# A change to a kernel

A Trainium2 kernel in raw Bass. Each change is traced through the code before it is run; then its result is given, and at the end why.

## The inputs

From the reference program:

~~~python
kernel_name = 'mk_gnn_ffn_d2_gnn_r8_2027c5'
~~~

The reference program's inputs, by name, type and shape:

~~~text
x: float32 [1250, 512]
src: int32 [41250]
dst: int32 [41250]
L0_gnn_wc: float32 [512, 512]
L0_gnn_wn: float32 [512, 512]
L0_gnn_bias: float32 [512]
L0_ffn_ln_g: float32 [512]
L0_ffn_ln_b: float32 [512]
L0_ffn_Wq: float32 [512, 512]
L0_ffn_Wk: float32 [512, 512]
L0_ffn_Wv: float32 [512, 512]
L0_ffn_Wo: float32 [512, 512]
L0_ffn_qn_g: float32 [64]
L0_ffn_kn_g: float32 [64]
L0_ffn_gate_W: float32 [512, 8]
L0_ffn_gate_b: float32 [8]
L0_ffn_W1: float32 [8, 512, 256]
L0_ffn_b1: float32 [8, 256]
L0_ffn_W2: float32 [8, 256, 512]
L0_ffn_b2: float32 [8, 512]
L1_gnn_W_self: float32 [512, 512]
L1_gnn_W_neigh: float32 [512, 512]
L1_gnn_bias: float32 [512]
L1_gnn_gamma: float32 [512]
L1_gnn_beta: float32 [512]
L1_ffn_pos_w: float32 [512, 1, 3]
L1_ffn_pos_b: float32 [512]
L1_ffn_qkv_w: float32 [1536, 512]
L1_ffn_qkv_b: float32 [1536]
L1_ffn_wo_w: float32 [512, 512]
L1_ffn_wo_b: float32 [512]
~~~

## The kernel

This version passes the check below. Parts that the changes do not touch are left out, as marked.

~~~python
from contextlib import ExitStack
import concourse.bass as bass
from concourse import mybir
F32 = mybir.dt.float32
F16 = mybir.dt.float16
F32R = mybir.dt.float32r
I32 = mybir.dt.int32
ALU = mybir.AluOpType
ACT = mybir.ActivationFunctionType
AX_X = mybir.AxisListType.X
P = 128
N = 1250
NT = (N + P - 1) // P
NP = NT * P
TAIL = N - (NT - 1) * P
D = 512
KD = D // P
# ... lines 18 to 22 left out
EG = (ET + P - 1) // P
# ... lines 24 to 26 left out
WIN = 32
# ... lines 28 to 31 left out
TOP = 229344
EX = 8
FF = 256
FB = EX * FF // P
EPS = 1e-5
L2_EPS = 1e-12
MASKED = -1e30
TAKEN = -3e38
CH = 320
NCH = NP // CH
BANK = 512
def pieces(n, most=BANK):
    return [(a, min(most, n - a)) for a in range(0, n, most)]
class Stage:
    def __init__(self, nc, m, ctx, name):
# ... lines 47 to 53 stand in the diff
        return self.ctx.enter_context(self.nc.psum_tensor(f"{self.name}_{name}", shape, F32))
def load_consts(nc, m, io):
    with ExitStack() as ctx:
        s = Stage(nc, m, ctx, "ld")
        (s_zeroed, s_nodes, s_made, s_small) = s.signals(
            "zeroed nodes made small")
        ruler_i = s.sb("ruler_i", [P, NP], I32)
        block = ctx.enter_context(nc.Block())
        @block.sync
        def _(sp):
            x = io["x"]
            sp.wait_ge(s_zeroed, 1)
            sp.dma_start(m.X[0:TAIL, NT - 1, :], x[(NT - 1) * P:N, :]).then_inc(s_nodes, 16)
            for a in (0, 3, 6):
                sp.dma_start(m.X[:, a:a + 3, :], x[a * P:(a + 3) * P, :].rearrange("(t p) d -> p t d", p=P)
                             ).then_inc(s_nodes, 16)
            sp.wait_ge(s_nodes, 64)
        @block.scalar
        def _(act):
            for vec, name in ((m.bias0, "L0_gnn_bias"), (m.bias1, "L1_gnn_bias"), (m.gamma1, "L1_gnn_gamma"),
                              (m.beta1, "L1_gnn_beta"), (m.wo_b, "L1_ffn_wo_b")):
                act.dma_start(vec[:, :], io[name].rearrange("(a d) -> a d", a=1).broadcast_to([P, D])
                              ).then_inc(s_small, 16)
            act.dma_start(m.v_b[:, :], io["L1_ffn_qkv_b"][2 * D:3 * D].rearrange("(a d) -> a d", a=1)
                          .broadcast_to([P, D])).then_inc(s_small, 16)
            act.wait_ge(s_small, 96)
        @block.gpsimd
        def _(pool):
            pool.memset(m.identf[:, :], 0.0).then_inc(s_made, 1)
            pool.memset(m.causal[:, :], 0.0).then_inc(s_made, 1)
            pool.memset(m.padded[:, :], 0.0).then_inc(s_made, 1)
            pool.memset(m.eps[:, 0:1], EPS).then_inc(s_made, 1)
            pool.memset(m.eps[:, 1:2], L2_EPS).then_inc(s_made, 1)
            pool.memset(m.ones[:, :], 1.0).then_inc(s_made, 1)
            pool.iota(ruler_i[:, :], [[1, NP]], base=0, channel_multiplier=0).then_inc(s_made, 1)
# ... lines 89 to 97 left out
        def _(dve):
            dve.memset(m.X[:, NT - 1, :], 0.0).then_inc(s_zeroed, 1)
            dve.wait_ge(s_made, 10)
            dve.tensor_copy(m.ruler[:, :], ruler_i[:, :])
            dve.tensor_copy(m.ident16[:, :], m.identf[:, :])
            for t in range(NT):
                if t == 0:
                    dve.wait_ge(s_nodes, 64)
                dve.bn_stats(m.stats[:, t, :], m.X[:, t, :])
def norm_scales(nc, m, twice=False):
    with ExitStack() as ctx:
        s = Stage(nc, m, ctx, "ns")
        (s_step, s_root) = s.signals(
            "step root")
        tmp = s.sb("tmp", [P, 3, NT])
        block = ctx.enter_context(nc.Block())
        @block.scalar
        def _(act):
            act.wait_ge(s_step, NT)
            act.activation(tmp[:, 0, :], m.mv[:, :, 1], ACT.Sqrt, bias=m.eps[:, 0:1]).then_inc(s_root, 1)
            if twice:
                act.wait_ge(s_step, NT + 3)
                act.activation(tmp[:, 2, :], tmp[:, 1, :], ACT.Sqrt, bias=m.eps[:, 0:1]).then_inc(s_root, 1)
        @block.vector
        def _(dve):
            for t in range(NT):
                dve.bn_aggr(m.mv[:, t, :], m.stats[:, t, :]).then_inc(s_step, 1)
            dve.wait_ge(s_root, 1)
            dve.reciprocal(m.scale[:, :], tmp[:, 0, :]).then_inc(s_step, 1)
            n = NT + 1
            dve.wait_ge(s_step, n)
            if twice:
                dve.tensor_tensor(tmp[:, 1, :], m.mv[:, :, 1], m.scale[:, :], ALU.mult).then_inc(s_step, 1)
                dve.wait_ge(s_step, n + 1)
                dve.tensor_tensor(tmp[:, 1, :], tmp[:, 1, :], m.scale[:, :], ALU.mult).then_inc(s_step, 1)
                dve.wait_ge(s_root, 2)
                dve.reciprocal(tmp[:, 2, :], tmp[:, 2, :]).then_inc(s_step, 1)
                dve.wait_ge(s_step, n + 3)
                dve.tensor_tensor(m.scale[:, :], m.scale[:, :], tmp[:, 2, :], ALU.mult).then_inc(s_step, 1)
# ... lines 137 to 142 left out
def count_edges(nc, m, io, ahead):
    NC = -(-N // CD)
    CW = CD * NT
    def spans(t):
        lo, hi = window(t), window(t) + WIN
# ... lines 148 to 155 left out
    with ExitStack() as ctx:
        s = Stage(nc, m, ctx, "ce")
        (s_blank, s_edges, s_tiles, s_base, s_split, s_flag, s_turned, s_cols, s_lined, s_flagged, s_onehot, s_used,
         s_closed, s_drained, s_flipped, s_kept, s_shift) = s.signals(
            "blank edges tiles base split flag turned cols lined flagged onehot used closed drained flipped kept "
            "shift")
        raw = s.sb("raw", [P, 2, EG, P], I32)
        part = s.sb("part", [P, 2, EG, P], I32)
# ... lines 164 to 176 left out
        block = ctx.enter_context(nc.Block())
# ... lines 178 to 181 left out
        def _(sp):
            sp.wait_ge(s_blank, 2)
            for n, name in enumerate(("src", "dst")):
                e = io[name]
                for g in range(EG):
                    rows = min(P, full - g * P)
# ... lines 188 to 191 left out
            for dst, src in ahead[1]:
                sp.dma_start(dst, src).then_inc(ahead[0], 16)
            sp.wait_ge(ahead[0], 16 * len(ahead[1]))
        @block.gpsimd
        def _(pool):
            pool.iota(tile_i[:, :], [[P, EG]], base=0, channel_multiplier=1).then_inc(s_tiles, 1)
            pool.memset(m.AT[:, :, NC * CD:NP], 0.0).then_inc(s_tiles, 1)
        @block.vector
        def _(dve):
            dve.memset(raw[:, 0, :, :], AWAY).then_inc(s_blank, 1)
            dve.memset(raw[:, 1, :, :], N - 1).then_inc(s_blank, 1)
# ... lines 203 to 321 left out
        def _(act):
            for c in range(NC):
                act.wait_ge(s_closed, c + 1)
                act.copy(m.AT[:, :, c * CD:(c + 1) * CD], ps_c[:, c % CHUNKS, 0:CW].rearrange("p (d a) -> p a d", a=NT)
                         ).then_inc(s_drained, 1)
                for j in whole(c):
                    act.wait_ge(s_flipped, j + 1)
                    act.activation(m.A[:, j, :], ps_f[:, 0:NP], ACT.Copy, accum_out=m.deg_d[:, j:j + 1]
                                   ).then_inc(s_kept, 1)
def node_rows(nc, m, xn, hi, lo):
    with ExitStack() as ctx:
        s = Stage(nc, m, ctx, "nr")
        (s_rows, s_high) = s.signals(
            "rows high")
        block = ctx.enter_context(nc.Block())
        @block.scalar
        def _(act):
            for t in range(NT):
                act.activation(xn[:, t, :], m.X[:, t, :], ACT.Identity, bias=m.shift[:, t:t + 1],
                               scale=m.scale[:, t:t + 1]).then_inc(s_rows, 1)
        @block.vector
        def _(dve):
            for t in range(NT):
                dve.wait_ge(s_rows, t + 1)
                dve.tensor_copy(hi[:, t, :], xn[:, t, :]).then_inc(s_high, 1)
        @block.gpsimd
        def _(pool):
            for t in range(NT):
                pool.wait_ge(s_high, t + 1)
                pool.tensor_tensor(lo[:, t, :], xn[:, t, :], hi[:, t, :], ALU.subtract)
def aggregate(nc, m, hi, lo, adj, agg, sums=None, spill=None):
    with ExitStack() as ctx:
        s = Stage(nc, m, ctx, "ag")
        (s_summed, s_kept_v, s_kept_a, s_spilled) = s.signals(
            "summed kept_v kept_a spilled")
        ps = s.psum("ps", [P, KD, BANK])
        block = ctx.enter_context(nc.Block())
        @block.sync
        def _(sp):
            if spill is not None:
                sp.dma_start(spill[:, :], m.AT[:, :, :].rearrange("p a d -> p (a d)")).then_inc(s_spilled, 16)
                sp.wait_ge(s_spilled, 16)
        @block.tensor
        def _(pe):
            with pe.Fori(0, NCH) as c:
                for f in range(KD):
                    pe.wait_ge(s_kept_a if f % 2 else s_kept_v, 2 * c + 1)
                    for t in range(NT):
                        for part in (hi, lo):
                            mm = pe.matmul(ps[:, f, 0:CH], part[:, t, f * P:(f + 1) * P],
                                           adj[:, t, bass.ts(c, CH)],
                                           start=(t == 0 and part is hi), stop=(t == NT - 1 and part is lo))
                    mm.then_inc(s_summed, 1)
        @block.vector
        def _(dve):
            for opened in (s_kept_v,):
                dve.sem_inc(opened, 1)
            if sums is not None:
                for a in range(NT):
                    dve.tensor_reduce(sums[:, a:a + 1], m.AT[:, a, :], AX_X, ALU.add)
            with dve.Fori(0, NCH) as c:
                for f in (0, 2):
                    dve.wait_ge(s_summed, KD * c + f + 1)
                    dve.tensor_copy(agg[:, f, bass.ts(c, CH)], ps[:, f, 0:CH]).then_inc(s_kept_v, 1)
        @block.scalar
        def _(act):
            for opened in (s_kept_a,):
                act.sem_inc(opened, 1)
            with act.Fori(0, NCH) as c:
                for f in (1, 3):
                    act.wait_ge(s_summed, KD * c + f + 1)
                    act.copy(agg[:, f, bass.ts(c, CH)], ps[:, f, 0:CH]).then_inc(s_kept_a, 1)
def graph_rows(nc, m, xn, agg, w_own, w_near, deg, bias, affine=None):
    with ExitStack() as ctx:
# ... lines 396 to 400 left out
        near = s.sb("near", [P, 2, KD, P])
        xt = s.sb("xt", [P, 2, KD, P])
        hsum = s.sb("hsum", [P, 2, D])
        st = s.sb("st", [P, 2, 6])
        mv = s.sb("mvh", [P, 2, 2])
        sc = s.sb("sc", [P, 2, 3])
        inv = s.sb("inv", [P, NT])
        ps_t = s.psum("ps_t", [P, 2, KD, P])
        ps_n = s.psum("ps_n", [P, 2, BANK])
        ps_o = s.psum("ps_o", [P, 2, BANK])
        block = ctx.enter_context(nc.Block())
        @block.gpsimd
        def _(pool):
            with pool.Fori(0, NT // 2) as i:
                for u in range(2):
                    pool.wait_ge(s_free_t, 2 * i + 1)
                    pool.tensor_copy(xs[:, u, :], xn[:, bass.ds(2 * i + u, 1), :]).then_inc(s_rows_in, 1)
        @block.scalar
        def _(act):
            with act.Fori(0, NT // 2) as i:
                for u in range(2):
                    t = 2 * i + u
                    act.wait_ge(s_near_done, 2 * i + 1)
                    act.copy(near[:, u, :, :], agg[:, :, bass.ts(t, P)]).then_inc(s_near_in, 1)
                    if affine:
                        act.wait_ge(s_step, 9 * t + 4)
                        act.activation(sc[:, u, 0:1], mv[:, u, 1:2], ACT.Sqrt, bias=m.eps[:, 0:1]
                                       ).then_inc(s_root, 1)
# ... lines 429 to 497 left out
def turn_weights(nc, m, raws, outs):
    with ExitStack() as ctx:
        s = Stage(nc, m, ctx, "tw")
        (s_turned, s_kept) = s.signals(
            "turned kept")
        ps = s.psum("ps", [P, 2, KD, P])
        block = ctx.enter_context(nc.Block())
        work = [(raw, out, b) for raw, out in zip(raws, outs) for b in range(raw.shape[1])]
        @block.tensor
        def _(pe):
            for n, (raw, out, b) in enumerate(work):
                if n >= 2:
                    pe.wait_ge(s_kept, n - 1)
                for k in range(KD):
                    mm = pe.transpose(ps[:, n % 2, k, :], raw[:, b, k * P:(k + 1) * P], m.identf[:, :])
                mm.then_inc(s_turned, 1)
        @block.vector
        def _(dve):
            for n, (raw, out, b) in enumerate(work):
                dve.wait_ge(s_turned, n + 1)
                dve.tensor_copy(out[:, :, b * P:(b + 1) * P], ps[:, n % 2, :, :]).then_inc(s_kept, 1)
# ... lines 519 to 522 left out
def causal_layer(nc, m, io, space, wqkv, gains, QO, KT, V, ahead):
    TN = H * NT
    HTS = VLAG + 2
    def width(t):
        return min((t + 1) * P, N)
    groups, before = [], [0]
# ... lines 529 to 540 left out
    with ExitStack() as ctx:
# ... lines 542 to 550 left out
        ht = space("ht", 61440 + 4096, [P, HTS, KD, P])
# ... lines 552 to 562 left out
        inv = space("inv", 147712, [P, TN])
        banks = s.psum("banks", [P, 8, BANK])
        block = ctx.enter_context(nc.Block())
# ... lines 566 to 573 left out
        def ps_t(q):
# ... lines 575 to 578 left out
        def turned(n):
# ... lines 580 to 635 left out
        def _(pe):
# ... lines 637 to 706 left out
            def weigh(v):
# ... lines 708 to 718 left out
                for k in range(max(ts) + 1):
                    rows = min(P, N - k * P)
# ... lines 721 to 734 left out
        def _(act):
            def normed(t):
                if t >= 2:
                    act.wait_ge(s_turned_x, t - 1)
                act.activation(hn[:, t % 2, :], m.X[:, t, :], ACT.Identity, bias=m.shift[:, t:t + 1],
                               scale=m.scale[:, t:t + 1]).then_inc(s_rows, 1)
            def squares(t, n):
                act.wait_ge(s_k_ps if n else s_q_ps, t + 1)
                if t:
                    act.wait_ge(s_summed, 2 * (t - 1) + n + 1)
                act.activation(sq[:, n, :], ps_qk(t, n), ACT.Square).then_inc(s_sq, 1)
            def keep_qk(t, n):
                act.wait_ge(s_qk_turned, 2 * t + n + 1)
                act.activation((KT if n else QO)[:, :, t * P:(t + 1) * P], ps_r(n), ACT.Copy,
                               scale=gains[:, 2 * KD + n:2 * KD + n + 1]).then_inc(s_qk_kept, 1)
            def root(t):
                act.wait_ge(s_summed, 2 * t + 2)
                if t:
                    act.wait_ge(s_inv, t)
                act.activation(ss[:, 1, :, :], ss[:, 0, :, :], ACT.Sqrt, bias=m.eps[:, 1:2]).then_inc(s_root, 1)
            def keep_v(t):
                act.wait_ge(s_v_ps, t + 1)
                act.copy(V[:, t, :], ps_v).then_inc(s_v_kept, 1)
# ... lines 758 to 776 left out
            def exponentials(n):
                w = width(SEQ[n % NT])
                act.wait_ge(s_maxed, n + 1)
                if n >= 4:
                    act.wait_ge(s_turned, before[n - 3])
                act.activation(exps(n)[:, 0:w], logits(n)[:, 0:w], ACT.Exp, bias=negm[:, n:n + 1],
                               accum_out=rsum[:, n:n + 1]).then_inc(s_exp, 1)
            def keep(n):
                for g, (a, w) in enumerate(groups[n]):
                    q = before[n] + g
                    if kept_by[q] == "act":
                        act.wait_ge(s_turned, q + 1)
                        w = -(-w // P) * P
                        act.copy(turned(n)[:, a:a + w], ps_t(q)[:, 0:w]).then_inc(s_kept_a, 1)
# ... lines 791 to 804 left out
        def _(dve):
            def scale_cols(t):
# ... lines 807 to 812 left out
                ins.then_inc(s_cols, 1)
            def sums(t, n):
                dve.wait_ge(s_sq, 2 * t + n + 1)
                if t and n == 0:
                    dve.wait_ge(s_root, t)
                dve.tensor_reduce(ss[:, 0, n, :], sq[:, n, :].rearrange("p (h d) -> p h d", h=H), AX_X, ALU.add
                                  ).then_inc(s_summed, 1)
            def unit(t):
                dve.wait_ge(s_root, t + 1)
                dve.reciprocal(ss[:, 2, :, :], ss[:, 1, :, :]).then_inc(s_inv, 1)
                dve.wait_ge(s_inv, t + 1)
# ... lines 824 to 830 left out
            dve.tensor_scalar(gains[:, 2 * KD + 1:2 * KD + 2], gains[:, 2 * KD + 1:2 * KD + 2], float(DH) ** 0.5,
                              None, ALU.mult).then_inc(s_gained, 1)
# ... lines 833 to 844 left out
            def largest(n):
                t = SEQ[n % NT]
                w = width(t)
                own = logits(n)[:, t * P:w]
                dve.wait_ge(s_scored, n + 1)
                dve.tensor_tensor(own, own, m.causal[:, 0:w - t * P], ALU.add).then_inc(s_masked, 1)
# ... lines 851 to 853 left out
            def invert(n):
                dve.wait_ge(s_exp, n + 1)
                dve.reciprocal(inv[:, n:n + 1], rsum[:, n:n + 1]).then_inc(s_inverse, 1)
# ... lines 857 to 861 left out
            def keep(n):
                for g, (a, w) in enumerate(groups[n]):
                    q = before[n] + g
                    if kept_by[q] == "dve":
                        dve.wait_ge(s_turned, q + 1)
                        dve.tensor_copy(turned(n)[:, a:a + w], ps_t(q)[:, 0:w]).then_inc(s_kept_d, 1)
            def keep_o(v):
                n = pairs[v][1]
                h, t = n // NT, SEQ[n % NT]
                dve.wait_ge(s_weighed, v + 1)
                dve.tensor_copy(QO[(h % 2) * DH:(h % 2 + 1) * DH, h // 2, t * P:(t + 1) * P], ps_o[DH:P, :]
                                ).then_inc(s_o_d, 1)
            for n in range(TN + LAG + 1):
                if n < TN:
                    largest(n)
                if 0 <= n - 1 < TN:
                    invert(n - 1)
                    if (n - 1) % 2 == 0:
                        normalise(n - 1)
                if n - LAG - 1 in pair_of:
# ... lines 882 to 888 stand in the diff
    def tiles(G):
        a, w = GROUPS[G]
        return range(a // P, (a + w + P - 1) // P)
    def rows(t):
        return P if t < NT - 1 else TAIL
    h_use, x_use = {}, {}
    for G in range(NG):
        if G == 0:
            for f in range(KD):
                h_use["own", 0, f] = len(h_use)
        for e in range(EX):
            for j in range(2):
                h_use["w1", G, e, j] = len(h_use)
            if G + 1 < NG:
# ... lines 903 to 910 left out
    with ExitStack() as ctx:
# ... lines 912 to 918 left out
        gx = space("gx", 147136, [P, 2, 4, EX])
        gs = space("gs", 147392, [P, 3, NT])
        gt = space("gt", 147520, [EX, BANK])
        ps_h = s.psum("ps_h", [P, HB, BANK])
        ps_x = s.psum("ps_x", [P, XB, BANK])
        ps_g = s.psum("ps_g", [P, BANK])
        block = ctx.enter_context(nc.Block())
        def h_bank(u):
            return ps_h[:, u % HB, :]
        def x_bank(v):
            return ps_x[:, v % XB, :]
        @block.sync
        def _(sp):
            w2_rows = io["L0_ffn_W2"].rearrange("e (b p) n -> p (e b) n", p=P)
# ... lines 933 to 939 stand in the diff
                if u >= HB:
                    pe.wait_ge(s_h_free, u - HB + 1)
            def open_x(v):
                if v >= XB:
                    pe.wait_ge(s_x_free, v - XB + 1)
            def own(G, f):
                u = h_use["own", G, f]
                a, w = GROUPS[G]
                open_h(u)
                for k in range(KD):
                    mm = pe.matmul(h_bank(u)[:, 0:w], wo[:, k, f * P:(f + 1) * P], QO[:, k, a:a + w],
                                   start=(k == 0), stop=(k == KD - 1))
                mm.then_inc(s_h_ps, 1)
            def logits(G):
                pe.wait_ge(s_h_free, h_use["own", G, KD - 1] + 1)
# ... lines 955 to 962 left out
            def w1_of(G, e):
                a, w = GROUPS[G]
                pe.wait_ge(s_h_free, h_use["own", G, KD - 1] + 1)
# ... lines 966 to 985 left out
            def w2_of(G, e):
                if G == 0 and e == 0:
                    pe.wait_ge(s_w2, 64)
                pe.wait_ge(s_h_free, h_use["w1", G, e, 1] + 1)
# ... lines 990 to 996 left out
            pe.wait_ge(s_early, early_done)
# ... lines 998 to 1018 left out
        def _(act):
            def keep(G, u, to):
                w = GROUPS[G][1]
                act.wait_ge(s_h_ps, u + 1)
                act.copy(to[:, 0:w], h_bank(u)[:, 0:w]).then_inc(s_h_free, 1)
            def keep_own(G, f):
                if G >= 2:
                    act.wait_ge(s_h_ps, h_use["w1", G - 2, EX - 1, 1] + 1)
                keep(G, h_use["own", G, f], yt[:, G % 2, f, :])
# ... lines 1028 to 1031 left out
            def gelu(G, e):
# ... lines 1033 to 1037 left out
                for j in range(2):
# ... lines 1039 to 1041 left out
                    act.activation(hid[:, n % HIDS, j, 0:w], h_bank(u)[:, 0:w], ACT.Gelu_apprx_tanh,
                                   bias=b1[:, f:f + 1]).then_inc(s_h_free, 1)
            act.wait_ge(s_early, early_done)
# ... lines 1045 to 1056 left out
        def _(dve):
            def gates(G):
# ... lines 1059 to 1062 left out
                most, total, inv = (gs[:, n, t0:t0 + nr] for n in range(3))
# ... lines 1064 to 1069 left out
                dve.tensor_reduce(total, gx[:, 1, 0:nr, :], AX_X, ALU.add).then_inc(s_step, 1)
                dve.wait_ge(s_step, 3 * G + 2)
                dve.reciprocal(inv, total).then_inc(s_step, 1)
                dve.wait_ge(s_step, 3 * G + 3)
                dve.tensor_tensor(g[:, t0:t0 + nr, :], gx[:, 1, 0:nr, :], inv.unsqueeze(2).broadcast_to([P, nr, EX]),
                                  ALU.mult).then_inc(s_gate, 1)
            def gate_rows(G):
                w = GROUPS[G][1]
                dve.wait_ge(s_gate_t, G + 1)
                if G:
                    dve.wait_ge(s_x_ps, x_use["b2", tiles(G - 1)[-1]] + 1)
                dve.tensor_copy(gt[:, 0:w], ps_g[0:EX, 0:w]).then_inc(s_gate_row, 1)
            def add(G, e):
                for t in tiles(G):
# ... lines 1084 to 1087 left out
                    if e == "b2":
                        dve.tensor_tensor(x_t, x_t, x_bank(v)[0:n, :], ALU.add).then_inc(s_x_free, 1)
# ... lines 1090 to 1105 left out
def conv_cols(nc, m, io, ct):
    with ExitStack() as ctx:
        s = Stage(nc, m, ctx, "cv")
        (s_small, s_rows, s_turned, s_cols, s_edge, s_mid, s_step) = s.signals(
            "small rows turned cols edge mid step")
# ... lines 1111 to 1113 left out
        ps_t = s.psum("ps_t", [P, 2, KD, P])
        block = ctx.enter_context(nc.Block())
        @block.sync
        def _(sp):
            sp.dma_start(taps[:, :, 0:3], io["L1_ffn_pos_w"].rearrange("(k p) a c -> p k (a c)", p=P)
                         ).then_inc(s_small, 16)
            sp.dma_start(taps[:, :, 3:4], io["L1_ffn_pos_b"].rearrange("(k p a) -> p k a", p=P, a=1)
                         ).then_inc(s_small, 16)
            sp.wait_ge(s_small, 32)
        @block.tensor
        def _(pe):
            for opened in (s_turned,):
                pe.sem_inc(opened, 1)
            with pe.Fori(0, NT // 2) as i:
                for u in range(2):
                    pe.wait_ge(s_rows, 2 * i + u + 1)
                    pe.wait_ge(s_cols, 2 * i + 1)
                    for k in range(KD):
                        mm = pe.transpose(ps_t[:, u, k, :], zn[:, u, k * P:(k + 1) * P], m.identf[:, :])
                    mm.then_inc(s_turned, 1)
        @block.scalar
        def _(act):
            with act.Fori(0, NT // 2) as i:
                for u in range(2):
                    t = 2 * i + u
                    act.wait_ge(s_turned, 2 * i + 1)
                    act.activation(zn[:, u, :], m.X[:, bass.ds(t, 1), :], ACT.Identity,
                                   bias=m.shift[:, bass.ds(t, 1)], scale=m.scale[:, bass.ds(t, 1)]
# ... lines 1142 to 1144 left out
            for k in range(KD):
                act.activation(ct[:, k, :], z[:, k, 1:NP + 1], ACT.Identity, scale=taps[:, k, 1:2],
                               bias=taps[:, k, 3:4]).then_inc(s_mid, 1)
# ... lines 1148 to 1168 left out
def top_qkv(nc, m, io, ct, wt, QO, KT, V):
    with ExitStack() as ctx:
# ... lines 1171 to 1177 left out
        block = ctx.enter_context(nc.Block())
        scale = float(D) ** -0.5
        @block.sync
        def _(sp):
            sp.dma_start(qb[:, :], io["L1_ffn_qkv_b"][0:2 * D].rearrange("(k p) -> p k", p=P)).then_inc(s_small, 16)
            sp.wait_ge(s_small, 16)
# ... lines 1184 to 1204 left out
        def _(act):
            with act.Fori(0, NT // 2) as i:
                for u in range(2):
                    t = 2 * i + u
                    act.wait_ge(s_v_ps, 2 * i + 1)
                    act.copy(cs[:, u, :, :], ct[:, :, bass.ts(t, P)]).then_inc(s_cut, 1)
# ... lines 1211 to 1227 left out
def top_attention(nc, m, QO, KT, V, wo, out):
    TN = H * NT
    LEFT, EXS, TOPS = 2, 3, 4
    groups = pieces(NP)
    NG = len(groups)
    RC = NP
    with ExitStack() as ctx:
# ... lines 1235 to 1253 left out
        inv = s.sb("inv", [P, TN])
        ps_s = [s.psum(f"ps_s{b}", [P, 3, BANK]) for b in range(2)]
        ps_t = s.psum("ps_t", [P, BANK])
        ps_o = s.psum("ps_o", [P, BANK])
        block = ctx.enter_context(nc.Block())
# ... lines 1259 to 1265 left out
        def _(sp):
# ... lines 1267 to 1277 left out
            for t in range(NT):
                rows = P if t < NT - 1 else TAIL
# ... lines 1280 to 1283 left out
        def _(pool):
# ... lines 1285 to 1308 left out
            def subtract(n):
# ... lines 1310 to 1326 left out
            for n in range(TN + 4):
# ... lines 1328 to 1333 left out
                hi, step = (n + 8) // NT, (n + 8) % NT
# ... lines 1335 to 1340 left out
        def _(pe):
# ... lines 1342 to 1352 left out
            def spread(n):
                pe.wait_ge(s_inv, n // 2 + 1)
                return pe.matmul(ps_t[:, 2 * P:3 * P], inv[:, n:n + 1].broadcast_to([P, P]), m.identf[:, :],
                                 start=True, stop=True)
            def turn(n, g):
# ... lines 1358 to 1367 left out
                mm.then_inc(s_turned, 1)
# ... lines 1369 to 1410 left out
            spread(TN - 1).then_inc(s_turned, 1)
# ... lines 1412 to 1414 left out
        def _(act):
            def exponentials(n):
                act.wait_ge(s_read, n + 1)
                act.wait_ge(s_negm, n + 1)
                if n >= EXS:
                    act.wait_ge(s_turned, NG * (n - EXS + 1))
                act.activation(ex[:, n % EXS, 0:N], logits(n)[:, 0:N], ACT.Exp, bias=negm[:, n:n + 1]
                               ).then_inc(s_exp, 1)
            def rest(n):
                act.wait_ge(s_topped, n + 1)
                lf = left[:, n % LEFT, :]
                act.activation(lf, lf, ACT.Exp, bias=negm[:, n:n + 1]).then_inc(s_rest, 1)
# ... lines 1427 to 1430 left out
            def keep(n, g):
                act.wait_ge(s_turned, NG * n + g + 1)
                if g == 0 and n >= 2:
                    act.wait_ge(s_weighed, n - 1)
                a, w = groups[g]
                if g == NG - 1 and n:
                    w += P
                    if n >= 3:
                        act.wait_ge(s_normed, n - 2)
                act.copy(pt[:, n % 2, a:a + w], ps_t[:, 0:w]).then_inc(s_kept, 1)
            def drain(n):
# ... lines 1442 to 1446 left out
                act.copy(ot[r, n % 2, :], ps_o[r, 0:P]).then_inc(s_drained, 1)
# ... lines 1448 to 1462 left out
            act.wait_ge(s_turned, NG * TN + 1)
            act.wait_ge(s_normed, TN - 2)
            act.copy(pt[:, TN % 2, RC:RC + P], ps_t[:, 2 * P:3 * P]).then_inc(s_kept, 1)
        @block.vector
        def _(dve):
# ... lines 1468 to 1477 left out
                dve.wait_ge(s_read, n + 1)
                dve.max(m8[:, n % TOPS, 8:16], lf).then_inc(s_max2, 1)
                dve.wait_ge(s_max2, n + 1)
                dve.match_replace(lf, m8[:, n % TOPS, 8:16], lf, TAKEN).then_inc(s_topped, 1)
            def invert(j):
                dve.wait_ge(s_sum, 2 * j + 2)
                dve.reciprocal(inv[:, 2 * j:2 * j + 2], rsum[:, 2 * j:2 * j + 2]).then_inc(s_inv, 1)
            for n in range(TN):
                largest(n)
                if n >= 2 and n % 2 == 0:
                    invert(n // 2 - 1)
            invert(TN // 2 - 1)
            for t in range(NT):
                x_t = m.X[:, t, :]
# ... lines 1492 to 1497 stand in the diff
        block = ctx.enter_context(nc.Block())
        @block.sync
        def _(sp):
            for dst, src in pairs:
                sp.dma_start(dst, src).then_inc(done, 16)
            sp.wait_ge(done, 16 * len(pairs))
def rows_of(w):
    return w.rearrange("(k p) n -> p k n", p=P)
class Memory:
    def __init__(self, nc, ctx):
        def sb(name, shape, dt=F32):
            return ctx.enter_context(nc.sbuf_tensor(name, shape, dt))
        self.stages = 0
        self.X = sb("X", [P, NT, D])
        self.identf = sb("identf", [P, P])
        self.ident16 = sb("ident16", [P, P], F16)
        self.ruler = sb("ruler", [P, NP], F16)
        self.causal = sb("causal", [P, P])
        self.ones = sb("ones", [P, P])
        self.padded = sb("padded", [P, NT])
        self.eps = sb("eps", [P, 2])
        self.stats = sb("stats", [P, NT, 6])
        self.mv = sb("mv", [P, NT, 2])
        self.scale = sb("scale", [P, NT])
        self.shift = sb("shift", [P, NT])
        self.deg_s = sb("deg_s", [P, NT])
        self.deg_d = sb("deg_d", [P, NT])
        self.bias0, self.bias1, self.gamma1, self.beta1, self.wo_b, self.v_b = (
            sb(name, [P, D]) for name in ("bias0", "bias1", "gamma1", "beta1", "wo_b", "v_b"))
def build(nc, io, out):
    with ExitStack() as whole, nc.allow_non_contiguous_dma(reason="vectors of a few hundred elements"):
        m = Memory(nc, whole)
        floor = TOP - nc.sbuf_bytes_remaining
        def space(name, at, shape, dt=F32):
            return nc.alloc_sbuf_tensor_at(name, shape, dt, offset=floor + at)
        at_kept = nc.dram_tensor("at_kept", (P, NT * NP), F16).ap()
# ... lines 1534 to 1536 left out
        with ExitStack() as ctx:
            m.AT = ctx.enter_context(nc.sbuf_tensor("AT", [P, NT, NP], F16))
            m.A = ctx.enter_context(nc.sbuf_tensor("A", [P, NT, NP], F16))
            wc = ctx.enter_context(nc.sbuf_tensor("wc", [P, KD, D], F32))
            wn = ctx.enter_context(nc.sbuf_tensor("wn", [P, KD, D], F32))
            w_in = ctx.enter_context(nc.semaphore("g0_in"))
            early = [(wc[:, :, :], rows_of(io["L0_gnn_wc"])), (wn[:, :, :], rows_of(io["L0_gnn_wn"]))]
            early += [(wqkv[:, n, :, :], rows_of(io[name])) for n, name in enumerate(("L0_ffn_Wq", "L0_ffn_Wk",
                                                                                     "L0_ffn_Wv"))]
            early += [(gains[:, c:c + KD], io[name].rearrange("(k p) -> p k", p=P))
                      for c, name in ((0, "L0_ffn_ln_g"), (KD, "L0_ffn_ln_b"))]
            early += [(gains[half * DH:(half + 1) * DH, c:c + 1], io[name].rearrange("(p a) -> p a", a=1))
                      for c, name in ((2 * KD, "L0_ffn_qn_g"), (2 * KD + 1, "L0_ffn_kn_g")) for half in range(2)]
            count_edges(nc, m, io, (w_in, early))
            graph_layer(nc, m, m.A, m.deg_s, wc, wn, m.bias0, sums=m.deg_s, spill=at_kept)
        QO = space("QO", 0, [P, KD, NP])
        KT = space("KT", 20480, [P, KD, NP])
        V = space("V", 40960, [P, NT, D])
        wo = space("wo0", 128000, [P, KD, D])
        gw = space("gw", 136192, [P, KD, EX])
        gb = space("gb", 136320, [1, EX])
        b1 = space("b1", 136352, [P, FB])
        b2 = space("b2", 136416, [EX, D])
# ... lines 1560 to 1566 stand in the diff
                     (gb[:, :], io["L0_ffn_gate_b"].rearrange("(a e) -> a e", a=1)),
                     (b1[:, :], io["L0_ffn_b1"].rearrange("e (b p) -> p (e b)", p=P)),
                     (b2[:, :], io["L0_ffn_b2"])]
# ... lines 1570 to 1591 stand in the diff
                    raw = r.enter_context(nc.sbuf_tensor("raw_q", [P, 4 * KD, D], F32))
                    load(nc, "f1", [(raw[:, 0:3 * KD, :], rows_of(io["L1_ffn_qkv_w"])),
                                    (raw[:, 3 * KD:4 * KD, :], rows_of(io["L1_ffn_wo_w"]))])
                    turn_weights(nc, m, [raw[:, 0:3 * KD, :], raw[:, 3 * KD:4 * KD, :]], [wt, wo])
                ct = pre.enter_context(nc.sbuf_tensor("ct", [P, KD, NP], F32))
                conv_cols(nc, m, io, ct)
                top_qkv(nc, m, io, ct, wt, QO, KT, V)
            top_attention(nc, m, QO, KT, V, wo, out)
def graph_layer(nc, m, adj, deg, w_own, w_near, bias, affine=None, sums=None, spill=None):
    with ExitStack() as ctx:
        s = Stage(nc, m, ctx, "gl")
        xn = s.sb("xn", [P, NT, D])
        agg = s.sb("agg", [P, KD, NP])
        norm_scales(nc, m)
        with ExitStack() as parts:
            p = Stage(nc, m, parts, "gp")
            hi = p.sb("hi", [P, NT, D], F16)
            lo = p.sb("lo", [P, NT, D], F16)
# ... lines 1610 to 1617 left out
def kernel(**inputs):
# ... lines 1619 to 1622 left out
    arrays, io = {}, {}
    for name in _INS:
        a = np.ascontiguousarray(inputs[name])
        arrays[f"in_{name}"] = a
        io[name] = nc.dram_tensor(f"in_{name}", a.shape, mybir.dt.from_np(a.dtype), kind="ExternalInput").ap()
# ... lines 1628 to 1631 left out
~~~

## The check

Each version is built for the chip and then run in the instruction-level simulator with its race detector on. The run must end, and the outputs must be finite and agree with the reference within bounds. A version can fail by a data race, a semaphore race, a deadlock, NaN or inf, wrong values, a read of memory that it has not written, or a refusal by the build. The simulator fills memory that was never written with NaN and refuses most reads of bytes that still belong to an earlier tile.

## Change 1, to the kernel above

~~~diff
--- before.py
+++ after.py
@@ -47,7 +47,9 @@
         m.stages += 1
         self.nc, self.ctx, self.name = nc, ctx, f"{name}{m.stages}"
     def signals(self, names):
-        return [self.ctx.enter_context(self.nc.semaphore(f"{self.name}_{n}")) for n in names.split()]
+        made = [self.nc.alloc_semaphore(name=f"{self.name}_{n}") for n in names.split()]
+        self.ctx.callback(self.nc.clear_and_free_semaphores, made)
+        return made
     def sb(self, name, shape, dt=F32):
         return self.ctx.enter_context(self.nc.sbuf_tensor(f"{self.name}_{name}", shape, dt))
     def psum(self, name, shape):
@@ -882,7 +884,7 @@
                     keep_o(pair_of[n - LAG - 1])
                 if 0 <= n - LAG < TN:
                     keep(n - LAG)
-def experts(nc, m, io, space, QO, wo, gw, gb, b1, b2, s_early, early_done, w1, w2, AT, at_kept):
+def experts(nc, m, io, space, QO, wo, gw, gb, b1, b2, s_early, early_done, w1, w2, AT, at_kept, ahead):
     GROUPS = pieces(N)
     NG = len(GROUPS)
     HB, XB, HIDS = 4, 3, 3
@@ -933,7 +935,10 @@
             for a in range(0, FB, FB // 4):
                 sp.dma_start(w2[:, a:a + FB // 4, :], w2_rows[:, a:a + FB // 4, :]).then_inc(s_w2, 16)
             sp.dma_start(AT[:, :, :].rearrange("p a d -> p (a d)"), at_kept[:, :]).then_inc(s_at, 16)
+            for dst, src in ahead[1]:
+                sp.dma_start(dst, src).then_inc(ahead[0], 16)
             sp.wait_ge(s_at, 16)
+            sp.wait_ge(ahead[0], 16 * len(ahead[1]))
         @block.tensor
         def _(pe):
             def open_h(u):
@@ -1492,6 +1497,255 @@
                 dve.wait_ge(s_biased, t + 1)
                 dve.wait_ge(s_projected, t + 1)
                 dve.tensor_tensor(x_t, x_t, proj_bank(t), ALU.add).then_inc(s_final, 1)
+def scale_groups():
+    return [range(0, 4), range(4, 8), range(8, NT)]
+def graph_last(nc, m, space, raw_ws, raw_wn, s_weights, weights_done):
+    CUTS = pieces(NP)
+    XR, XT = 3, 2
+    with ExitStack() as ctx:
+        s = Stage(nc, m, ctx, "gz")
+        (s_rows, s_high, s_low_v, s_low_p, s_turned, s_cols, s_own, s_own_kept, s_summed, s_kept_v, s_kept_a, s_near,
+         s_added, s_biased, s_inv, s_seen, s_aggr, s_root, s_step, s_done, s_seen2, s_aggr2, s_root2, s_step2, s_mv,
+         s_dev, s_scaled, s_w_turned, s_w_kept) = s.signals(
+            "rows high low_v low_p turned cols own own_kept summed kept_v kept_a near added biased inv seen aggr "
+            "root step done seen2 aggr2 root2 step2 mv dev scaled w_turned w_kept")
+        hi = space("hi1", 0, [P, NT, D], F16)
+        lo = space("lo1", 10240, [P, NT, D], F16)
+        own = space("own1", 20480, [P, NT, D])
+        agg = space("agg1", 61440, [P, KD, NP])
+        xn = space("xn1", 81920, [P, XR, D])
+        xt = space("xt1", 40960, [P, XT, KD, P])
+        h = space("h1", 45056, [P, 3, D])
+        ws = space("ws", 150400, [P, KD, D])
+        wn = space("wn1", 158592, [P, KD, D])
+        weights = [(raw_ws, ws, b) for b in range(KD)] + [(raw_wn, wn, b) for b in range(KD)]
+        st = space("st1", 98304, [P, NT, 6])
+        mv = space("mv1", 98560, [P, NT, 2])
+        sc = space("sc1", 98656, [P, 2, NT])
+        inv = space("inv1", 98752, [P, NT])
+        tmp = space("tmp1", 98816, [P, NT])
+        ps_a = s.psum("ps_a", [P, KD, BANK])
+        ps_t = s.psum("ps_t", [P, 2, KD, P])
+        ps_n = s.psum("ps_n", [P, 2, BANK])
+        block = ctx.enter_context(nc.Block())
+        groups = scale_groups()
+        @block.gpsimd
+        def _(pool):
+            for t in range(NT):
+                if t % 2 == 0:
+                    pool.wait_ge(s_high, t + 1)
+                    pool.tensor_tensor(lo[:, t, :], xn[:, t % XR, :], hi[:, t, :], ALU.subtract).then_inc(s_low_p, 1)
+            for t in range(NT):
+                pool.wait_ge(s_own_kept, t + 1)
+                pool.tensor_tensor(own[:, t, :], own[:, t, :], m.bias1[:, :], ALU.add).then_inc(s_biased, 1)
+                pool.wait_ge(s_rows, t + 1)
+                pool.tensor_tensor(m.X[:, t, :], m.X[:, t, :], m.beta1[:, :], ALU.add).then_inc(s_biased, 1)
+        @block.tensor
+        def _(pe):
+            def turn_rows(t):
+                pe.wait_ge(s_rows, t + 1)
+                if t >= 2:
+                    pe.wait_ge(s_cols, t - 1)
+                for k in range(KD):
+                    mm = pe.transpose(ps_t[:, t % 2, k, :], xn[:, t % XR, k * P:(k + 1) * P], m.identf[:, :])
+                mm.then_inc(s_turned, 1)
+            def turn_weight(w):
+                raw, _out, b = weights[w]
+                if w >= KD:
+                    pe.wait_ge(s_w_kept, w - KD + 1)
+                for k in range(KD):
+                    mm = pe.transpose(ps_a[:, w % KD, k * P:(k + 1) * P], raw[:, b, k * P:(k + 1) * P], m.identf[:, :])
+                mm.then_inc(s_w_turned, 1)
+            def own_rows(t):
+                if t == 0:
+                    pe.wait_ge(s_w_kept, KD)
+                pe.wait_ge(s_cols, t + 1)
+                if t >= 2:
+                    pe.wait_ge(s_own_kept, t - 1)
+                for k in range(KD):
+                    mm = pe.matmul(ps_n[:, t % 2, :], xt[:, t % XT, k, :], ws[:, k, :],
+                                   start=(k == 0), stop=(k == KD - 1))
+                mm.then_inc(s_own, 1)
+            def gather(c):
+                a, w = CUTS[c]
+                for f in range(KD):
+                    if c:
+                        pe.wait_ge(s_kept_a if f % 2 else s_kept_v, 2 * (c - 1) + f // 2 + 1)
+                    else:
+                        pe.wait_ge(s_w_kept, KD + f + 1)
+                    for t in range(NT):
+                        if c == 0 and f == 0:
+                            pe.wait_ge(s_low_v if t % 2 else s_low_p, t // 2 + 1)
+                        for part in (hi, lo):
+                            mm = pe.matmul(ps_a[:, f, 0:w], part[:, t, f * P:(f + 1) * P], m.AT[:, t, a:a + w],
+                                           start=(t == 0 and part is hi), stop=(t == NT - 1 and part is lo))
+                    mm.then_inc(s_summed, 1)
+            def near(t):
+                pe.wait_ge(s_kept_a, 2 * (t // 4) + 2)
+                pe.wait_ge(s_kept_v, 2 * (t // 4) + 2)
+                if t < 2:
+                    pe.wait_ge(s_own_kept, NT)
+                else:
+                    pe.wait_ge(s_added, t - 1)
+                for k in range(KD):
+                    mm = pe.matmul(ps_n[:, t % 2, :], agg[:, k, t * P:(t + 1) * P], wn[:, k, :],
+                                   start=(k == 0), stop=(k == KD - 1))
+                mm.then_inc(s_near, 1)
+            pe.wait_ge(s_weights, weights_done)
+            for w in range(KD):
+                turn_weight(w)
+            turn_rows(0)
+            for t in range(NT):
+                if t + 1 < NT:
+                    turn_rows(t + 1)
+                own_rows(t)
+                if t < KD:
+                    turn_weight(KD + t)
+            gather(0)
+            gather(1)
+            for t in range(0, 4):
+                near(t)
+            gather(2)
+            for t in range(4, NT):
+                near(t)
+        @block.scalar
+        def _(act):
+            def normed(t):
+                if t >= XR:
+                    act.wait_ge(s_turned, t - XR + 1)
+                    act.wait_ge(s_low_v if (t - XR) % 2 else s_low_p, (t - XR) // 2 + 1)
+                act.activation(xn[:, t % XR, :], m.X[:, t, :], ACT.Identity, bias=m.shift[:, t:t + 1],
+                               scale=m.scale[:, t:t + 1]).then_inc(s_rows, 1)
+                act.wait_ge(s_rows, t + 1)
+                act.copy(hi[:, t, :], xn[:, t % XR, :]).then_inc(s_high, 1)
+            def keep_own(t):
+                act.wait_ge(s_own, t + 1)
+                act.copy(own[:, t, :], ps_n[:, t % 2, :]).then_inc(s_own_kept, 1)
+            def keep(c):
+                a, w = CUTS[c]
+                for f in (1, 3):
+                    act.wait_ge(s_summed, KD * c + f + 1)
+                    act.copy(agg[:, f, a:a + w], ps_a[:, f, 0:w]).then_inc(s_kept_a, 1)
+            def root(t):
+                act.wait_ge(s_aggr, t + 1)
+                act.activation(sc[:, 0, t:t + 1], mv[:, t, 1:2], ACT.Sqrt, bias=m.eps[:, 0:1]).then_inc(s_root, 1)
+            def roots(i):
+                a, b = groups[i][0], groups[i][-1] + 1
+                act.wait_ge(s_aggr2, b)
+                act.activation(tmp[:, a:b], m.mv[:, a:b, 1], ACT.Sqrt, bias=m.eps[:, 0:1]).then_inc(s_root2, 1)
+            act.wait_ge(s_mv, NT)
+            act.activation(tmp[:, :], m.mv[:, :, 1], ACT.Sqrt, bias=m.eps[:, 0:1]).then_inc(s_dev, 1)
+            act.wait_ge(s_scaled, 2)
+            normed(0)
+            normed(1)
+            for t in range(NT):
+                if t + 2 < NT:
+                    normed(t + 2)
+                keep_own(t)
+            keep(0)
+            keep(1)
+            for t in range(0, 4):
+                root(t)
+            keep(2)
+            for t in range(4, 8):
+                root(t)
+            roots(0)
+            roots(1)
+            for t in range(8, NT):
+                root(t)
+            roots(2)
+        @block.vector
+        def _(dve):
+            def keep_weight(w):
+                _raw, out, b = weights[w]
+                dve.wait_ge(s_w_turned, w + 1)
+                dve.tensor_copy(out[:, :, b * P:(b + 1) * P], ps_a[:, w % KD, :].rearrange("p (k c) -> p k c", k=KD)
+                                ).then_inc(s_w_kept, 1)
+            def low(t):
+                dve.wait_ge(s_high, t + 1)
+                dve.tensor_tensor(lo[:, t, :], xn[:, t % XR, :], hi[:, t, :], ALU.subtract).then_inc(s_low_v, 1)
+            def keep_cols(t):
+                dve.wait_ge(s_turned, t + 1)
+                if t >= XT:
+                    dve.wait_ge(s_own, t - XT + 1)
+                dve.tensor_copy(xt[:, t % XT, :, :], ps_t[:, t % 2, :, :]).then_inc(s_cols, 1)
+            def keep(c):
+                a, w = CUTS[c]
+                for f in (0, 2):
+                    dve.wait_ge(s_summed, KD * c + f + 1)
+                    dve.tensor_copy(agg[:, f, a:a + w], ps_a[:, f, 0:w]).then_inc(s_kept_v, 1)
+            def moments(t):
+                dve.wait_ge(s_near, t + 1)
+                dve.wait_ge(s_biased, 2 * t + 1)
+                if t >= 3:
+                    dve.wait_ge(s_done, t - 2)
+                dve.scalar_tensor_tensor(out=h[:, t % 3, :], in0=ps_n[:, t % 2, :], scalar=inv[:, t:t + 1],
+                                         in1=own[:, t, :], op0=ALU.mult, op1=ALU.add).then_inc(s_added, 1)
+                dve.wait_ge(s_added, t + 1)
+                dve.bn_stats(st[:, t, :], h[:, t % 3, :]).then_inc(s_seen, 1)
+                dve.wait_ge(s_seen, t + 1)
+                dve.bn_aggr(mv[:, t, :], st[:, t, :]).then_inc(s_aggr, 1)
+            def affine(t):
+                ht = h[:, t % 3, :]
+                dve.wait_ge(s_aggr, t + 1)
+                dve.scalar_tensor_tensor(out=ht, in0=ht, scalar=mv[:, t, 0:1], in1=m.gamma1[:, :],
+                                         op0=ALU.subtract, op1=ALU.mult).then_inc(s_step, 1)
+                dve.wait_ge(s_root, t + 1)
+                dve.reciprocal(sc[:, 1, t:t + 1], sc[:, 0, t:t + 1]).then_inc(s_step, 1)
+                dve.wait_ge(s_biased, 2 * t + 2)
+                dve.wait_ge(s_step, 2 * t + 2)
+                dve.scalar_tensor_tensor(out=m.X[:, t, :], in0=ht, scalar=sc[:, 1, t:t + 1], in1=m.X[:, t, :],
+                                         op0=ALU.mult, op1=ALU.add).then_inc(s_done, 1)
+                dve.wait_ge(s_done, t + 1)
+                dve.bn_stats(m.stats[:, t, :], m.X[:, t, :]).then_inc(s_seen2, 1)
+            def scales(i):
+                a, b = groups[i][0], groups[i][-1] + 1
+                dve.wait_ge(s_seen2, b)
+                for t in groups[i]:
+                    dve.bn_aggr(m.mv[:, t, :], m.stats[:, t, :]).then_inc(s_aggr2, 1)
+                dve.wait_ge(s_root2, i + 1)
+                dve.reciprocal(m.scale[:, a:b], tmp[:, a:b]).then_inc(s_step2, 1)
+                dve.wait_ge(s_step2, 2 * i + 1)
+                dve.scalar_tensor_tensor(out=m.shift[:, a:b], in0=m.mv[:, a:b, 0], scalar=-1.0, in1=m.scale[:, a:b],
+                                         op0=ALU.mult, op1=ALU.mult).then_inc(s_step2, 1)
+            for t in range(NT):
+                dve.bn_aggr(m.mv[:, t, :], m.stats[:, t, :]).then_inc(s_mv, 1)
+            dve.tensor_tensor(inv[:, :], m.deg_d[:, :], m.padded[:, :], ALU.add).then_inc(s_inv, 1)
+            dve.wait_ge(s_dev, 1)
+            dve.reciprocal(m.scale[:, :], tmp[:, :]).then_inc(s_scaled, 1)
+            dve.wait_ge(s_scaled, 1)
+            dve.scalar_tensor_tensor(out=m.shift[:, :], in0=m.mv[:, :, 0], scalar=-1.0, in1=m.scale[:, :],
+                                     op0=ALU.mult, op1=ALU.mult).then_inc(s_scaled, 1)
+            dve.wait_ge(s_inv, 1)
+            dve.tensor_scalar(inv[:, :], inv[:, :], 1.0, None, ALU.max).then_inc(s_inv, 1)
+            dve.wait_ge(s_inv, 2)
+            dve.reciprocal(inv[:, :], inv[:, :]).then_inc(s_inv, 1)
+            dve.wait_ge(s_inv, 3)
+            for w in range(KD):
+                keep_weight(w)
+            keep_cols(0)
+            for t in range(NT):
+                if t % 2:
+                    low(t)
+                if t + 1 < NT:
+                    keep_cols(t + 1)
+                if t < KD:
+                    keep_weight(KD + t)
+            keep(0)
+            keep(1)
+            for t in range(0, 4):
+                moments(t)
+                affine(t)
+            keep(2)
+            for t in range(4, 8):
+                moments(t)
+                affine(t)
+            scales(0)
+            scales(1)
+            for t in range(8, NT):
+                moments(t)
+                affine(t)
+            scales(2)
 def load(nc, name, pairs):
     with ExitStack() as ctx:
         done = ctx.enter_context(nc.semaphore(f"{name}_loaded"))
@@ -1560,7 +1814,10 @@
         w1 = [space(f"w1_{e}", 150400 + 4096 * e if e < 6 else 138624 + 4096 * (e - 6), [P, KD, FF]) for e in range(EX)]
         w2 = space("w2", 20480, [P, FB, D])
         AT = space("AT1", 102400, [P, NT, NP], F16)
+        raw_ws = space("raw_ws", 53248, [P, KD, D])
+        raw_wn = space("raw_wn", 90112, [P, KD, D])
         with ExitStack() as ctx:
+            g1_in = ctx.enter_context(nc.semaphore("g1_in"))
             w1_in = ctx.enter_context(nc.semaphore("w1_in"))
             early = [(wo[:, :, :], rows_of(io["L0_ffn_Wo"])),
                      (gw[:, :, :], io["L0_ffn_gate_W"].rearrange("(k p) e -> p k e", p=P)),
@@ -1570,22 +1827,16 @@
             early += [(w1[e][:, :, :], rows_of(io["L0_ffn_W1"][e])) for e in range(EX)]
             norm_scales(nc, m, twice=True)
             causal_layer(nc, m, io, space, wqkv, gains, QO, KT, V, (w1_in, early))
-            experts(nc, m, io, space, QO, wo, gw, gb, b1, b2, w1_in, 16 * len(early), w1, w2, AT, at_kept)
-        m.AT = AT
-        with ExitStack() as ctx:
-            raw = ctx.enter_context(nc.sbuf_tensor("raw_g", [P, 2, KD, D], F32))
-            ws = ctx.enter_context(nc.sbuf_tensor("ws", [P, KD, D], F32))
-            wn = ctx.enter_context(nc.sbuf_tensor("wn1", [P, KD, D], F32))
-            load(nc, "g1", [(raw[:, 0, :, :], rows_of(io["L1_gnn_W_self"])),
-                            (raw[:, 1, :, :], rows_of(io["L1_gnn_W_neigh"]))])
-            turn_weights(nc, m, [raw[:, 0, :, :], raw[:, 1, :, :]], [ws, wn])
-            graph_layer(nc, m, m.AT, m.deg_d, ws, wn, m.bias1, affine=(m.gamma1, m.beta1))
+            experts(nc, m, io, space, QO, wo, gw, gb, b1, b2, w1_in, 16 * len(early), w1, w2, AT, at_kept,
+                    (g1_in, [(raw_ws[:, :, :], rows_of(io["L1_gnn_W_self"])),
+                             (raw_wn[:, :, :], rows_of(io["L1_gnn_W_neigh"]))]))
+            m.AT = AT
+            graph_last(nc, m, space, raw_ws, raw_wn, g1_in, 32)
         with ExitStack() as ctx:
             QO = ctx.enter_context(nc.sbuf_tensor("QO1", [P, KD, NP], F32))
             KT = ctx.enter_context(nc.sbuf_tensor("KT1", [P, KD, NP], F32))
             V = ctx.enter_context(nc.sbuf_tensor("V1", [P, NT, D], F32))
             wo = ctx.enter_context(nc.sbuf_tensor("wo1", [P, KD, D], F32))
-            norm_scales(nc, m)
             with ExitStack() as pre:
                 wt = pre.enter_context(nc.sbuf_tensor("wt", [P, KD, 3 * D], F32))
                 with ExitStack() as r:
~~~

### Trace

1. Hunks in order.
- `signals` takes its semaphores from `alloc_semaphore` and registers one `clear_and_free_semaphores` callback for the list.
- `experts` gains `ahead`; its SP queue issues two more DMAs and waits on `ahead[0]`.
- New `graph_last`: fixed SBUF buffers, `ps_a` (4 banks), `ps_t` (2), `ps_n` (2), 29 semaphores.
- `build` adds `raw_ws`, `raw_wn` and `g1_in`, replaces `load`, `turn_weights` and `graph_layer` with `graph_last`, and drops the later `norm_scales`.

2. Can the list clear run while a stage still uses the semaphores? `signals` registers its callback before buffers and `Block` are entered. An ExitStack unwinds in reverse, so the block closes first. `callback(fn, made)` passes the list as one argument, and unpacking a list works as before. Only the builder's internals stay unseen.

3. Addresses, in bytes per partition. `w2` is 16*512*4 = 32768: 20480–53248. `raw_ws` is 53248–61440 and `raw_wn` 90112–98304; `AT1` is 102400–128000. In `graph_last`: `hi1` 0–10240, `lo1` –20480, `own1` –40960, `xt1` –45056, `h1` –51200, then `raw_ws`, `agg1` 61440–81920, `xn1` –88064, then `raw_wn`, `st1` 98304–98544, `mv1` 98560–98640, `sc1` 98656–98736, `inv1` 98752–98792, `tmp1` 98816–98856. `ws` is 150400–158592 and `wn1` –166784. None of those that `graph_last` uses overlap.

4. Do the early DMAs hit a live buffer of `experts`? `V` (40960–61440) belongs to the finished causal block. The declarations of `yt` and `hid` are left out. Their uses suggest 16384 and 12288 bytes, exactly the gap 61440–90112, which fits but does not prove placement. No printed line conflicts.

5. `g1_in` gets 2*16 = 32. SP waits for 32 and PE waits `s_weights, weights_done` = 32. The Trainium skill's DMA page says only the full count shows that all data landed; here the wait is for the sum of both, so partial counts cannot satisfy it.

6. Initial scales. DVE runs ten `bn_aggr`; ACT waits `s_mv` 10, writes `tmp`, increments `s_dev`. DVE waits 1, writes `m.scale`, waits `s_scaled` 1, writes `m.shift`. Its read of `m.mv` is ordered through `s_dev`. `inv` waits 1, 2, 3 between its in-place steps. ACT waits `s_scaled` 2 before `normed(0)`. `deg_d + padded`, then max 1, keeps the reciprocal finite.

7. Weights. `turn_weight(w)` fills bank w%4, and DVE copies `W[b*P+c, k*P+p]` to `out[p,k,b*P+c]`, a true transpose as in `turn_weights`. `own_rows(0)` waits `s_w_kept` 4. w=4 waits 1 and w=7 waits 4, so each bank was read. `gather(0)` at f waits 5+f, so bank f is free; f=3 waits 8, hence `wn` is complete before any `near`.

8. Ring `xn`, three slots. `normed(3)` waits `s_turned` 1 and `s_low_p` 1; `normed(4)` waits `s_turned` 2 and `s_low_v` 1; `normed(9)` waits `s_turned` 7 and `s_low_p` 4 (rows 0,2,4,6). Each covers the slot's readers, and `s_low` follows `s_high`, covering ACT's own copy.

9. `ps_t` and `xt`. `turn_rows(2)` waits `s_cols` 1, `turn_rows(9)` waits 8. `keep_cols(2)` waits `s_own` 1, `keep_cols(9)` waits 8. `own_rows(2)` waits `s_own_kept` 1. Each names the previous user of the slot.

10. Is there a cycle in this loop? PE t=0: `turn_rows(1)`, `own_rows(0)`, `turn_weight(4)`; DVE t=0 needs turned 2 and w_turned 5, both available. DVE t=1 does `low(1)`, then needs turned 3 and own 1. PE t=1 needs rows 3, which ACT's t=0 trip gives before `keep_own(0)`. Middle: `normed(6)` at ACT t=4 needs turned 4 and `low(3)`; DVE reaches `low(3)` after w_turned 7, given by PE t=2. Last: `turn_rows(9)` needs rows 10 from ACT t=7, whose need is `low(6)` on Pool with `s_high` 7. Pool finishes its first loop before waiting for `s_own_kept`, and nothing in this phase waits on `s_biased`. No cycle.

11. Gather. The cuts are (0,512), (512,512), (1024,256), each within a bank. The first group waits for low rows at each t; the last, t=9, waits `s_low_v` 5. For c=1, f=0..3 wait kept_v 1, kept_a 1, kept_v 2, kept_a 2; for c=2 they wait 3, 3, 4, 4. Each bank is drained before reuse, as the PSUM page's bank rule requires. `start` occurs once per bank group.

12. Near. t=0 waits kept 2/2 and `s_own_kept` 10; t=2 waits `s_added` 1; t=4 waits kept 4/4 and added 3; t=8 waits kept 6/6 and added 7. `near(3)` stands before `gather(2)`, while DVE does rows 0–3 before `keep(2)`, so neither waits for the other's later work. ACT `root(0..3)` follows `keep(1)` and precedes `keep(2)`; `s_aggr` 4 comes from DVE row 3.

13. Row update. Pool adds bias after `s_own_kept` t+1, making `s_biased` 2t+1; it adds beta after `s_rows` t+1, making 2t+2. `moments(t)` waits 2t+1 and the write to `m.X` waits 2t+2. At t=3, `h` slot 0 waits `s_done` 1; at t=9, 7. `s_step` is 2t+2 before the scaled add. `s_added`, `s_seen` and `s_aggr` order the same-engine reads that the DVE page warns about. The result is x + beta + (h−mean)*gamma/std. The old count fits: `9 * t + 4` marks moments ready, leaving five steps for inverse, scale, gamma, beta and add.

14. Scales replacing `norm_scales`. `scales(0)` makes `s_aggr2` 4, ACT `roots(0)` gives `s_root2` 1, and `s_step2` waits 1. `scales(1)`: 8, 2, 3. `scales(2)`: 10, 3, 5. ACT order is root 4–7, roots 0, roots 1, root 8–9, roots 2, matching DVE. All ten columns of `m.scale` and `m.shift` are written before `conv_cols`. Overwriting `tmp` is safe after `s_scaled` 2.

15. Legality: PSUM totals eight banks; Pool touches only SBUF; each DVE instruction has at most one PSUM input. fp16 parts multiply fp16 `AT`, as in `aggregate`.

16. Forecast: every slot, bank and count closes. The riskiest new access is the DMA into `raw_ws` and `raw_wn` beside the experts' buffers. The printed bounds of `w2` and `AT1`, and PE's wait for 32, close what is visible; the left-out declarations are the remaining doubt. A pass is expected.

Verdict before the run: it passes the check (chance of passing: 85 in 100).

### Result

The version failed with a semaphore race.

~~~text
SemaphoreRace: SP (I-126) waits for semaphore $101 ce2_blank >= 2 but is not ordered after Pool (I-121) (cleared it to 0), which can make it false again: on hardware the wait may pass before that, after it, or never.
~~~

## Trying a fix

Step 2 of the trace asks whether the clear comes too early for its own stage, and stops there. The message is about the next stage. SP (I-126) is `sp.wait_ge(s_blank, 2)` in `count_edges`, whose `s_blank` is `ce2_blank`, $101. Pool (I-121) cleared $101 before; most likely it is the clear that ends stage `ld1`, after which the number was free and handed out again. The new `self.ctx.callback(self.nc.clear_and_free_semaphores, made)` puts that clear behind the closed block, and nothing holds SP back until Pool has done it. If DVE's `memset` increments came first, the clear would wipe them out. A repair must order every clear before the next user of the number. The line is shared by all stages, so it is mended once in `signals`: taking each semaphore from `nc.semaphore` again restores the release under which the stages passed. `graph_last` and the early loads stay.

~~~diff
--- before.py
+++ after.py
@@ -48,7 +48,5 @@
         self.nc, self.ctx, self.name = nc, ctx, f"{name}{m.stages}"
     def signals(self, names):
-        made = [self.nc.alloc_semaphore(name=f"{self.name}_{n}") for n in names.split()]
-        self.ctx.callback(self.nc.clear_and_free_semaphores, made)
-        return made
+        return [self.ctx.enter_context(self.nc.semaphore(f"{self.name}_{n}")) for n in names.split()]
     def sb(self, name, shape, dt=F32):
         return self.ctx.enter_context(self.nc.sbuf_tensor(f"{self.name}_{name}", shape, dt))
~~~

The version before the change reused semaphore numbers through `nc.semaphore` and passed, so the race on `ce2_blank` should go, and the same race at every later stage with it. The 29 semaphores of `graph_last` plus `g1_in` stay far below 256. The remaining risk is a second fault in `graph_last` or in the loads beside `experts`, which this early message would have hidden; the printed counts and addresses close there, while the left-out declarations cannot be checked. Chance of passing: 85 in 100.

The patched version stopped with an error in the simulator.

~~~text
RuntimeError: Attempt to update semaphore #103 ta16_biased but uncleared and last updated by ld1_small
~~~

### A second try, on top of the first

The first try's cause holds, but its patch fell short: the race on `ce2_blank` is gone, and the need that the list clear met now shows. `ta16_biased` got #103, last updated as `ld1_small`. So release through `nc.semaphore` leaves the count standing. With the 29 semaphores of `graph_last` the fresh numbers likely run out in stage `ta16`, and `ld1_small` had been raised to 96. This repair clears before reuse and also puts an all-engine meeting between the clear and the reuse. Therefore `signals` first allocates the new stage's semaphores and then clears and frees those of the stage before, whose block has closed. The freed numbers become available only to what follows the new stage's block, and Pool passes that block's end after its clear. `load`, `g1_in` and `w1_in` also allocate only after such a block.

~~~diff
--- before.py
+++ after.py
@@ -47,6 +47,11 @@
         m.stages += 1
         self.nc, self.ctx, self.name = nc, ctx, f"{name}{m.stages}"
+        self.m = m
     def signals(self, names):
-        return [self.ctx.enter_context(self.nc.semaphore(f"{self.name}_{n}")) for n in names.split()]
+        made = [self.nc.alloc_semaphore(name=f"{self.name}_{n}") for n in names.split()]
+        if self.m.held:
+            self.nc.clear_and_free_semaphores(self.m.held)
+        self.m.held = made
+        return made
     def sb(self, name, shape, dt=F32):
         return self.ctx.enter_context(self.nc.sbuf_tensor(f"{self.name}_{name}", shape, dt))
@@ -1761,4 +1766,5 @@
             return ctx.enter_context(nc.sbuf_tensor(name, shape, dt))
         self.stages = 0
+        self.held = []
         self.X = sb("X", [P, NT, D])
         self.identf = sb("identf", [P, P])
~~~

Each number is cleared by Pool before one whole block and reused only after it, so neither the stale count nor the unordered clear remains, provided the end of a block joins all engines, as the buffers passed between stages already need. Two neighbouring stages now hold semaphores together, which the 256 should bear. The last stage's are never freed. Risks are a build that objects to that, the unseen order of the free list, and a later fault in `graph_last`. Chance of passing: 77 in 100.

The patched version passed the check.

The pass confirms that clearing the previous stage's list before the new block removes both the race and the uncleared reuse; the patch cures the fault and keeps the list clear. It settles nothing about a chip, nor about the unseen end of `Block`. The second try's "Each number is cleared by Pool" holds only for the numbers taken in `signals`: `g0_in`, `g1_in`, `w1_in` and the semaphore of `load` still come from `nc.semaphore`, and the patch does not clear them. The pass shows only that no such leftover count was met in this run. The first forecast's "reused semaphore numbers through `nc.semaphore`" is refuted as far as it implies raised numbers, and 256 was no measure of the numbers still unused. That they ran out stays likely. How much `graph_last` added to this is not counted: the change also drops stages with semaphores of their own, and the list of `graph_rows` is left out.

## Why change 1 failed

Two rules decide the case, both from the messages. A new owner's wait must be ordered after the old owner's clear, which can make it false again, and a semaphore last updated under an old name must hold no count when its new owner updates it. Before the change, `nc.semaphore` probably met both by handing out numbers that no earlier stage had raised: the first try brought it back and failed only at `ta16_biased`. In the patched version the block between the clear and the reuse likely supplies the order; its closing code is not printed.

A chip could be harmed too (not run). By the architecture page of the Trainium skill, the engines run in parallel and meet only through semaphores. SP could pass on an old count, or the clear could wipe DVE's increments and leave SP waiting for ever.

The trace in hindsight. Step 2 went wrong. It asked "Can the list clear run while a stage still uses the semaphores?" and looked only backwards, to the block just closed. It then accepted the clear with "Only the builder's internals stay unseen". Step 16 repeated the error: it named the DMA into `raw_ws` and `raw_wn` as the riskiest access and the left-out declarations as the remaining doubt, although the changed clear touches every stage.

The diff shows a clear and a free in one call. Nothing printed after it makes other engines wait: the next `signals` allocates, buffers are entered, and a new `Block` opens with `sp.wait_ge(s_blank, 2)` as the first printed SP line. Asking which engine performs the clear, and what holds SP and DVE behind it, would have raised the question.

The trace also did not ask why the change touched `signals` at all. Step 1 lists the 29 semaphores of `graph_last` beside the new clear. The run of the first try shows what the clear was for: without it, a later stage is given a number that still holds an old count. That the 29 new semaphores brought this about is likely, but the message does not say so. The patched version passed with the slot, bank and count arithmetic of steps 3 to 14 unchanged.

To carry over. When a change alters how semaphores are cleared and freed between blocks, check both sides of the clear: the last old use before it, and the first wait or increment of whichever new semaphore can take the same number after it. Before taking the clear out, check that no later stage is given a number that still holds a count.
